# A change to a kernel

A Trainium2 kernel in Tile for eight cores. Each change is traced through the code before it is run; then its result is given, and at the end why.

## The kernel

This version passes the check below. Parts that the changes do not touch are left out, as marked.

~~~python
import ml_dtypes
import numpy as np
from contextlib import ExitStack
import concourse.bass as bass
import concourse.tile as tile
from concourse import mybir
from concourse.masks import make_identity
F32 = mybir.dt.float32
BF = mybir.dt.bfloat16
I32 = mybir.dt.int32
F16 = mybir.dt.float16
ENG = mybir.EngineType
NF = 3776
ACT = mybir.ActivationFunctionType
ALU = mybir.AluOpType
AX = mybir.AxisListType
GROUPS = [list(range(8))]
EPS = 1e-5
def input_shard_spec():
    all8 = (("core_a", "core_b", "hbm"), None)
    spec = {n: all8 for n in ("L0_ffn_W1", "L0_ffn_W3", "L0_ffn_W2", "L1_attn_Wk", "L1_attn_Wv", "L1_attn_Wr", "L1_attn_Wo")}
    spec["L0_attn_x"] = ("core_a", None, None)
    return spec
def _hadamard(n):
    h = np.ones((1, 1), np.float32)
    while h.shape[0] < n:
        h = np.block([[h, h], [h, -h]])
    return h
def _steps():
    m = np.zeros((128, 224), np.float32)
    for p in range(128):
        c = p % 32 + 1
        m[p, 96 + c] = 1.0
        if c == 32:
            m[p, 96 + c:] = 1.0
    return m
def _thresholds():
    c = (np.arange(128) % 32 + 1)[:, None]
    return np.tile(np.where(c > np.arange(32)[None, :], -1e30, 0.0).astype(np.float32), (1, 4))
def kernel(tc: tile.TileContext, ins: dict, outs: list) -> None:
    nc = tc.nc
    v, a, g, t, sy = nc.vector, nc.scalar, nc.gpsimd, nc.tensor, nc.sync
    out = outs[0]
    es = ExitStack()
    with es:
        es.enter_context(tc.manual_schedule(engines={ENG.PE, ENG.Activation, ENG.DVE, ENG.SP, ENG.Pool}))
        sb = es.enter_context(tc.sbuf_pool(name="sb", bufs=1))
        wk2 = es.enter_context(tc.sbuf_pool(name="wk2", bufs=2))
        ps = es.enter_context(tc.psum_pool(name="ps", bufs=1))
        def S(shape, dt=BF, name=None):
            return sb.tile(shape, dt, name=name)
        def PG(shape, dt=F32):
            return ps.tile(shape, dt, name="pg", tag="g", bufs=4)
        def PS2(shape, dt=F32):
            return ps.tile(shape, dt, name="ps2", tag="s", bufs=2)
        x_sb = S([128, 4, 256], BF, "x_sb")
        xv = ins["L0_attn_x"][0, :, :].rearrange("(n p) d -> p n d", p=128)
        wkv_n = S([128, 256], BF, "wkv_n")
        def load_nat(name, nm, ob, eng=sy):
            tl = S([128, ob, ins[name].shape[1]], BF, nm)
            eng.dma_start(tl[:], ins[name][:, :].rearrange("(o p) i -> p o i", p=128))
            return tl
        sy.dma_start(x_sb[:, 0:2, :], xv[:, 0:2, :])
        wq_n = load_nat("L0_attn_wq", "wq_n", 2)
        sy.dma_start(x_sb[:, 2:4, :], xv[:, 2:4, :])
        sy.dma_start(wkv_n[0:64, :], ins["L0_attn_wk"][:, :])
        sy.dma_start(wkv_n[64:128, :], ins["L0_attn_wv"][:, :])
        stp_d = nc.inline_tensor(_steps().astype(ml_dtypes.bfloat16))
        thr_d = nc.inline_tensor(_thresholds().astype(ml_dtypes.bfloat16))
        stp = S([128, 224], BF, "stp")
        thr = S([128, 4, 32], BF, "thr")
        sy.dma_start(stp[:], stp_d[:, :])
        sy.dma_start(thr[:].rearrange("p g r -> p (g r)"), thr_d[:, :])
        w13_n = S([128, 2, 256], BF, "w13_n")
        sy.dma_start(w13_n[:, 0, :], ins["L0_ffn_W1"][:, :])
        sy.dma_start(w13_n[:, 1, :], ins["L0_ffn_W3"][:, :])
        w2_n = S([32, 1024], BF, "w2_n")
        sy.dma_start(w2_n[:], ins["L0_ffn_W2"][:, :])
        wt_n = S([32, 4, 256], BF, "wt_n")
        for i, nm in enumerate(("Wk", "Wv", "Wr", "Wo")):
# ... lines 81 to 84 left out
        cols = {}
        def load_col(nm, eng=sy):
            c = S([128, 2], BF, "c_" + nm)
            eng.dma_start(c[:], ins["L1_attn_" + nm][:].rearrange("(k p) -> p k", p=128))
            cols[nm] = c
        for nm in ("tmk", "tmv"):
            load_col(nm)
        wo_n = load_nat("L0_attn_wo", "wo_n", 2)
# ... lines 93 to 100 left out
        wds = S([128, 30, 256], BF, "wds")
        def load_exp(dst, nm):
            srcw = ins[nm][:, :, :].rearrange("e (p k) f -> p e (k f)", k=2)
            for q in range(4):
                sy.dma_start(dst[:, 8 * q:8 * q + 8, :, :].rearrange("p e k f -> p e (k f)"), srcw[:, 8 * q:8 * q + 8, :])
        load_exp(wgs, "L1_ffn_wg")
        def small_loads():
            for nm in ("tmr", "w", "br"):
                load_col(nm, g)
            g.dma_start(bo_r[:], ins["L1_attn_bo"][:].unsqueeze(0))
            for i, nm in enumerate(("u", "bk", "w")):
                g.dma_start(bz_r[i:i + 1, :], ins["L1_attn_" + nm][:].unsqueeze(0))
            g.dma_start(sgn[:], sgn_d[:, :])
            g.dma_start(bv_r[:], ins["L1_attn_bv"][:].unsqueeze(0))
            g.dma_start(gw[:, :, 0:32], ins["L1_ffn_gate_w"][:, :].rearrange("(p k) e -> p k e", k=2))
            g.dma_start(gw[:, :, 32:33], ins["L1_ffn_seg"][:, :].rearrange("(p k) e -> p k e", k=2))
        def late_loads():
            sy.dma_start(sgs[:], ins["L1_ffn_sg"][:, :].rearrange("(p k) f -> p k f", k=2))
            sy.dma_start(sus[:], ins["L1_ffn_su"][:, :].rearrange("(p k) f -> p k f", k=2))
            load_exp(wus, "L1_ffn_wu")
        def last_loads():
            sdv, wdv = ins["L1_ffn_sd"], ins["L1_ffn_wd"][:, :, :].rearrange("e f d -> (e f) d")
            sy.dma_start(wds[:, 0:5, :], sdv[0:640, :].rearrange("(n p) d -> p n d", p=128))
            sy.dma_start(wds[0:64, 5, :], sdv[640:704, :])
            sy.dma_start(wds[64:128, 5, :], wdv[0:64, :])
            for n0, n1 in ((0, 8), (8, 16), (16, 23)):
                sy.dma_start(wds[:, 6 + n0:6 + n1, :],
                             wdv[64 + 128 * n0:64 + 128 * n1, :].rearrange("(n p) d -> p n d", p=128))
            sy.dma_start(wds[0:64, 29, :], wdv[3008:3072, :])
        a.preload_act_table_set("natural_log_exp_and_others")
        ident = S([128, 128], BF, "ident")
        make_identity(nc, ident[:])
        tri = S([128, 128], BF, "tri")
        g.memset(tri[:], 1.0)
        g.affine_select(out=tri[:], in_=tri[:], compare_op=ALU.is_ge, fill=0.0, base=0,
                        pattern=[[1, 128]], channel_multiplier=-1)
        hz = S([128, 32], F32, "hz")
        g.memset(hz[:], 1.0)
        g.memset(hz[:, 0:8:4], 0.0)
        wqT = S([128, 2, 8, 128], BF, "wqT")
        g.memset(wqT[:, :, 4:8, :], 0.0)
        Pb = [S([128, 4, 8, 128], BF, f"P{i}") for i in range(2)]
        wkT = S([128, 2, 2, 128], BF, "wkT")
        V9 = S([128, 4, 8, 9], F16, "V9")
        onesf = S([128, 128], F32, "onesf")
        ones1 = S([1, 128], BF, "ones1")
        sgn_d = nc.inline_tensor(np.repeat(np.array([[1.0], [1.0], [-1.0]], np.float32), 128, axis=1).astype(ml_dtypes.bfloat16))
        sgn = S([3, 128], BF, "sgn")
        epst = S([128, 1], F32, "epst")
        sums = S([128, 4], F32, "sums")
        hr = S([128, 72], F16, "hr")
        C = S([128, 2, 40], F32, "C")
# ... lines 153 to 168 left out
        b4 = (pid // 4) * 4
        isel = S([128, 160], F16, "isel")
        v.tensor_copy(isel[:, 0:128], ident[:])
        v.tensor_copy(isel[:, 128:160], ident[:, bass.ds(j * 32, 32)])
        id16 = isel[:, 0:128]
        ajunk = S([128, 512], BF, "ajunk")
        for P in Pb:
            for kb in range(1, 4):
                g.memset(P[:, kb, :, 0:32 * kb], 0.0)
        def warm(n, cols_=512):
            pw = PG([128, 512], F32)
            for _ in range(n):
                t.matmul(pw[:, 0:cols_], lhsT=zer[:, 0:128], rhs=zer[:, 0:cols_], start=True, stop=True)
        def small(nm):
            return wk2.tile([128, 1], F32, name=nm)
        def rsq(var, eps, tag):
            l = small(tag + "l")
            r = small(tag + "r")
            a.activation(l[:], var, ACT.Ln, bias=eps)
            a.activation(r[:], l[:], ACT.Exp, scale=-0.5)
            return r
        def stats(src, tag):
            st = wk2.tile([128, 6], F32, name=tag + "st")
            mv = wk2.tile([128, 2], F32, name=tag + "mv")
            v.bn_stats(st[:], src)
            v.bn_aggr(mv[:], st[:])
            return mv
        def ln_pair(py, xc, vx, eps, tag, mid=None):
            mv = stats(py, tag)
            r = rsq(mv[:, 1:2], eps, tag + "a")
            yc = wk2.tile([128, 256], F32, name="yc")
            v.tensor_scalar(yc[:], py, mv[:, 0:1], None, ALU.subtract)
            junk = wk2.tile([128, 256], F32, name="junk")
# ... lines 202 to 212 left out
            return xh, xcn, v2
        def to_feature_major(src, dst, step=False, eng=None):
            p = PG([128, 2, 128], F16)
            for k in range(2):
                in_ = src[:, k:256:2] if step else src[:, k * 128:(k + 1) * 128]
                t.transpose(p[:, k, :], in_, id16)
            if eng is v:
                v.tensor_copy(dst, p[:])
            else:
                a.copy(dst, p[:])
        mv4 = S([128, 4, 2], F32, "mv4")
        xh = S([128, 4, 256], F16, "xh")
        xT = S([128, 2, 512], F16, "xT")
        xoT = S([128, 2, 128], F16, "xoT")
        wvT = S([128, 2, 64], BF, "wvT")
        Ksb = S([128, 2, 512], BF, "Ksb")
        Qsb = S([128, 2, 4, 128], BF, "Qsb")
        r4 = []
        pt = {}
        ptile = []
        def ap_kb(kb):
            v.tensor_scalar(xh[:, kb, :], x_sb[:, kb, :], mv4[:, kb, 0:1], r4[kb], ALU.subtract, ALU.mult)
        def tr_kb(kb):
            if kb % 2 == 0:
                ptile.append(PS2([128, 2, 512], F32))
            p = ptile[-1][:, kb % 2, 0:320].rearrange("p (k f) -> p k f", k=2)
            for k in range(2):
                t.matmul(p[:, k, :], lhsT=xh[:, kb, k * 128:(k + 1) * 128], rhs=isel[:], start=True, stop=True)
            pt[kb] = p
        def ev_o(kb):
            v.tensor_copy(xoT[:, :, kb * 32:(kb + 1) * 32], pt[kb][:, :, 128:160])
        def ev_x(kb):
            a.copy(xT[:, :, kb * 128:(kb + 1) * 128], pt[kb][:, :, 0:128])
        def k_proj0():
            p = PG([128, 2, 128], F32)
            for s in range(2):
                for k in range(2):
                    t.matmul(p[:, s, :], lhsT=wkT[:, k, s, :], rhs=xT[:, k, 0:128], start=(k == 0), stop=(k == 1))
            v.tensor_scalar(Ksb[:, :, 0:128], p[:], kb1[:], None, ALU.add)
        def k_proj13():
            for s in range(2):
                p = PG([128, 384], F32)
                for k in range(2):
                    t.matmul(p[:], lhsT=wkT[:, k, s, :], rhs=xT[:, k, 128:512], start=(k == 0), stop=(k == 1))
                if s == 0:
                    v.tensor_scalar(Ksb[:, s, 128:512], p[:], kb1[:], None, ALU.add)
                else:
                    a.activation(Ksb[:, s, 128:512], p[:], ACT.Identity, bias=kb1[:])
        def q_proj(s, eng):
            p = PG([128, 4, 128], F32)
            for gg in range(4):
                for k in range(2):
                    t.matmul(p[:, gg, :], lhsT=wqT[:, k, 4 * s + gg, :], rhs=xoT[:, k, :], start=(k == 0), stop=(k == 1))
            if eng is v:
                v.tensor_copy(Qsb[:, s, :, :], p[:])
            else:
                a.copy(Qsb[:, s, :, :], p[:])
        kb1 = S([128, 1], F32, "kb1")
        v.tensor_reduce(kb1[:], ident[:, 8:128:32], axis=AX.X, op=ALU.add)
        mask = S([128, 32], BF, "mask")
        v.tensor_copy(mask[:], tri[:, bass.ds(j * 32, 32)])
        def wq_prep(s):
            p = PG([128, 2, 128], BF)
            for k in range(2):
                t.transpose(p[:, k, :], wq_n[:, s, k * 128:(k + 1) * 128], ident[:])
            for k in range(2):
                a.activation(wqT[:, k, 4 * s:4 * s + 4, :].rearrange("p g (r w) -> p r g w", w=32)[:, :, :, 0:8],
                             p[:, k, :].rearrange("p (r g d) -> p r g d", g=4, d=8), ACT.Sign)
        def bn(kb):
            st = wk2.tile([128, 6], F32, name="st4", bufs=4)
            v.bn_stats(st[:], x_sb[:, kb, :])
            return st
        lr = S([128, 4], F32, "lr")
        rs4 = S([128, 4], F32, "rs4")
        def rsq2(k0):
            a.activation(lr[:, k0:k0 + 2], mv4[:, k0:k0 + 2, 1], ACT.Ln, bias=epst[:])
            a.activation(rs4[:, k0:k0 + 2], lr[:, k0:k0 + 2], ACT.Exp, scale=-0.5)
        for kb in range(4):
            r4.append(rs4[:, kb:kb + 1])
        warm(8)
        a.activation(ajunk[:], wq_n[:].rearrange("p o i -> p (o i)"), ACT.Abs, accum_out=sums[:, 0:1])
        st0 = bn(0)
        st1 = bn(1)
        v.bn_aggr(mv4[:, 0, :], st0[:])
        v.bn_aggr(mv4[:, 1, :], st1[:])
        rsq2(0)
        st2 = bn(2)
        st3 = bn(3)
        v.bn_aggr(mv4[:, 2, :], st2[:])
        v.bn_aggr(mv4[:, 3, :], st3[:])
        a.activation(ajunk[:, 0:256], wkv_n[:], ACT.Abs, accum_out=sums[:, 3:4])
        pkv = PG([128, 2, 128], BF)
        for k in range(2):
            t.transpose(pkv[:, k, :], wkv_n[:, k * 128:(k + 1) * 128], ident[:])
        rsq2(2)
        ap_kb(0)
        ap_kb(1)
        tr_kb(0)
        tr_kb(1)
        v.tensor_scalar(sums[:, 1:3], hl[:], sums[:, 3:4], None, ALU.mult)
        ap_kb(2)
        ap_kb(3)
        psm = PG([128, 4], F32)
        t.matmul(psm[:, 0:3], lhsT=onesf[:], rhs=sums[:, 0:3], start=True, stop=True)
        wq_prep(0)
        tr_kb(2)
        tr_kb(3)
        a.activation(wkT[:].rearrange("p k s (r w) -> p k (s r) w", w=32)[:, :, :, 0:8],
                     pkv[:, :, 0:64].rearrange("p k (h d) -> p k h d", d=8), ACT.Sign)
        a.activation(wvT[:], pkv[:, :, 64:128], ACT.Sign)
        scl = S([128, 4], F32, "scl")
        v.tensor_scalar(scl[:, 1:3], psm[:, 1:3], 1.0 / 16384, EPS, ALU.mult, ALU.max)
        v.tensor_scalar(scl[:, 0:1], psm[:, 0:1], 1.0 / 65536, EPS, ALU.mult, ALU.max)
        ev_o(0)
        ev_o(1)
        esc = S([128, 1], F32, "esc")
        v.scalar_tensor_tensor(esc[:], scl[:, 0:1], float(1.0 / np.sqrt(8.0)), scl[:, 1:2], ALU.mult, ALU.mult)
        ev_o(2)
        fi = S([1, 1], I32, "fi")
        v.tensor_scalar(fi[:], esc[0:1, :], float(60.0 / 524288), None, ALU.is_gt)
        ev_o(3)
        ev_x(0)
        wq_prep(1)
        for kb in range(1, 4):
            ev_x(kb)
        k_proj0()
        q_proj(0, a)
        q_proj(1, v)
        k_proj13()
        stj = S([128, 128], BF, "stj")
        v.tensor_copy(stj[:], stp[:, bass.ds((3 - j) * 32, 128)])
        flag = nc.values_load(fi[0:1, 0:1], engines=[ENG.PE, ENG.DVE], min_val=0, max_val=1)
        def v_proj():
            p = PG([128, 4, 64], F32)
            for kb in range(4):
                for k in range(2):
                    t.matmul(p[:, kb, :], lhsT=xT[:, k, kb * 128:(kb + 1) * 128], rhs=wvT[:, k, :], start=(k == 0), stop=(k == 1))
            v.tensor_copy(V9[:, :, :, 0:8], p[:].rearrange("p n (h d) -> p n h d", d=8))
        Mk = S([128, 512], F32, "Mk")
        mx = S([128, 2, 4, 4], F32, "mx")
        Lm = S([128, 128], BF, "Lm")
        pslow = PG([128, 512], F32)
        chain = tc.alloc_semaphore("chain")
        with tc.If(flag > 0):
            done = {}
            with tc.tile_critical(name="rowmax", done=done):
                n_ = [0]
                def seq(eng, ins_fn):
                    eng.wait_ge(chain, n_[0])
                    ins_fn().then_inc(chain, 1)
                    n_[0] += 1
                for kb in range(4):
                    seq(v, lambda: v.memset(Lm[:], 0.0))
                    if kb:
                        seq(v, lambda: v.memset(Lm[:, 0:32 * kb], -1e30))
                    seq(v, lambda: v.tensor_scalar(Lm[:, 32 * kb:32 * kb + 32], mask[:], 1e30, -1e30, ALU.mult, ALU.add))
                    seq(t, lambda: t.matmul(pslow[:, 0:128], lhsT=Lm[:], rhs=ident[:], start=True, stop=True))
                    seq(v, lambda: v.tensor_copy(Mk[:, kb * 128:(kb + 1) * 128], pslow[:, 0:128]))
                for s in range(2):
                    for r in range(4):
                        for gg in range(4):
                            seq(t, lambda: t.matmul(pslow[:], lhsT=Qsb[32 * r:32 * r + 9, s, gg, :],
                                                    rhs=Ksb[32 * r:32 * r + 9, s, :], start=True, stop=True,
                                                    tile_position=(32 * r, 0)))
                            seq(v, lambda: v.tensor_tensor(pslow[:], pslow[:], Mk[:], ALU.add))
                            seq(v, lambda: v.tensor_reduce(mx[:, s, r, gg:gg + 1], pslow[:], axis=AX.X, op=ALU.max))
                for s in range(2):
                    for gg in range(4):
                        seq(v, lambda: v.memset(Lm[:], 0.0))
                        seq(v, lambda: v.tensor_scalar(Lm[:, 8:128:32], mx[:, s, :, gg], -1.0, None, ALU.mult))
                        seq(t, lambda: t.matmul(pslow[:, 0:128], lhsT=Lm[:], rhs=ident[:], start=True, stop=True))
                        seq(v, lambda: v.tensor_tensor(Qsb[:, s, gg, :], Qsb[:, s, gg, :], pslow[:, 0:128], ALU.add))
                done[(chain, n_[0])] = [Qsb, mx, Mk, Lm, pslow]
        fill = []
        xr0 = S([128, 256], F32, "xr0")
        xc0 = S([128, 256], F32, "xc0")
        mv0 = S([128, 2], F32, "mv0")
        epsa = S([128, 1], F32, "epsa")
        def f_res():
            px = PG([128, 256], F32)
            for kb in range(4):
                t.matmul(px[32 * kb:32 * kb + 32, :], lhsT=isel[:, 128:160], rhs=x_sb[:, kb, :], start=True, stop=True,
                         tile_position=(0, 32 * kb))
            v.tensor_copy(xr0[:], px[:])
        def f_res2():
            st = wk2.tile([128, 6], F32, name="st0")
            v.bn_stats(st[:], xr0[:])
            v.bn_aggr(mv0[:], st[:])
            v.tensor_scalar(xc0[:], xr0[:], mv0[:, 0:1], None, ALU.subtract)
        def f_voA():
            v.tensor_reduce(sums[:, 3:4], wo_n[:].rearrange("p o i -> p (o i)"), axis=AX.X, op=ALU.add,
                            apply_absolute_value=True)
        def f_vo():
            p = PG([128, 1], F32)
            t.matmul(p[:], lhsT=onesf[:], rhs=sums[:, 3:4], start=True, stop=True)
            v.tensor_scalar(scl[:, 3:4], p[:], 1.0 / 65536, EPS, ALU.mult, ALU.max)
            vo = small("vo")
            v.tensor_tensor(vo[:], scl[:, 2:3], scl[:, 3:4], ALU.mult)
            v.tensor_tensor(vo[:], vo[:], vo[:], ALU.mult)
            v.reciprocal(vo[:], vo[:])
            v.tensor_scalar(epsa[:], vo[:], EPS, None, ALU.mult)
# ... lines 414 to 423 left out
        def f_w2():
# ... lines 425 to 428 left out
            for i, d in enumerate((4, 2, 1)):
                cv = w2f[i][:].rearrange("p (x two d) f -> p x two d f", two=2, d=d)
                nv = w2f[i + 1][:].rearrange("p (x two d) f -> p x two d f", two=2, d=d)
                if d == 4:
                    A_, B_, C_, D_ = cv[:, 0, 0], cv[:, 0, 1], nv[:, 0, 0], nv[:, 0, 1]
                else:
                    A_, B_, C_, D_ = cv[:, :, 0], cv[:, :, 1], nv[:, :, 0], nv[:, :, 1]
                g.tensor_tensor(C_, A_, B_, ALU.add)
                g.tensor_tensor(D_, A_, B_, ALU.subtract)
        def f_w2h():
            p = PG([128, 256], F32)
            t.matmul(p[:], lhsT=had[:], rhs=w2f[3][:].rearrange("p a b -> p (a b)"), start=True, stop=True)
            v.tensor_copy(s2, p[:])
        def f_w13():
            p = PG([128, 2, 2, 128], BF)
            for w in range(2):
                for k in range(2):
                    t.transpose(p[:, w, k, :], w13_n[:, w, k * 128:(k + 1) * 128], ident[:])
            v.tensor_copy(s13, p[:])
        def f_wt():
            p = PG([128, 4, 2, 32], BF)
            for w in range(4):
                for k in range(2):
                    t.transpose(p[:, w, k, :], wt_n[:, w, k * 128:(k + 1) * 128], ident[0:32, 0:32])
            for w in range(2):
                v.tensor_tensor(s4[:, 2 * w:2 * w + 2], p[:, w].unsqueeze(1).to_broadcast([128, 2, 2, 32]),
                                tms[:, 2 * w:2 * w + 2, :].unsqueeze(3).to_broadcast([128, 2, 2, 32]), ALU.mult)
            v.tensor_copy(s4[:, 4:6], p[:, 2:4])
# ... lines 457 to 460 left out
        def consts():
            g.tensor_scalar(n2w[:], cols["w"][:], -2.0, None, ALU.mult)
            g.tensor_scalar(n64w[:], cols["w"][:], -64.0, None, ALU.mult)
            g.tensor_copy(brf[:], cols["br"][:])
            g.tensor_copy(tmr[:], cols["tmr"][:])
        def f_send():
            with tc.collective(replica_groups=GROUPS, shared_outs=[rcv[:]], sems=1) as cc:
                (rs,) = cc.sems
                inc = cc.remote_dma_broadcast_einops(rcv[:], snd[:], remote_sem=rs, repeat="R p f -> S p R f")
                cc.wait_inc(rs, inc, acquire=[rcv[:]])
            sy.dma_start(gate[:], rcv[0:1, 7, 1150:1152])
            late_loads()
            small_loads()
            consts()
        gate = S([1, 2], BF, "gate")
        def W13(w, k, hb):
            return rcv[:, hb, (2 * w + k) * 128:(2 * w + k + 1) * 128]
        def W2P(hi):
            return rcv[:, :, 512 + 32 * hi:512 + 32 * hi + 32].bitcast(F16)
        wts = S([128, 10, 256], BF, "wts")
        def f_wts():
            g.tensor_copy(wts[:].rearrange("p i (r f) -> p r i f", r=8),
                          rcv[:, :, 768:1088].rearrange("p r (i f) -> p r i f", f=32))
        def WTl(i, k, h):
            return wts[:, 2 * i + k, h * 128:(h + 1) * 128]
        def WTr(i, k):
            o = 768 + (2 * i + k) * 32
            return rcv[:, :, o:o + 32]
        po = ps.tile([128, 32, 9], F32, name="po", tag="g", bufs=4)
        groups = [(s, rp) for s in range(2) for rp in range(2)]
        items = [(gi, kb) for gi in range(4) for kb in range(4)]
        sc_t = {}
        def scores(n):
            gi, kb = items[n]
            s, rp = groups[gi]
            nq = 128 - 32 * kb
            pss = PS2([128, 2, 512], F32)
            for r2 in range(2):
                r = 2 * rp + r2
                t.matmul(pss[:, r2, 0:4 * nq].rearrange("p (g q) -> p g q", g=4),
                         lhsT=Ksb[32 * r:32 * r + 9, s, kb * 128:(kb + 1) * 128],
                         rhs=Qsb[32 * r:32 * r + 9, s, :, 32 * kb:128],
                         start=True, stop=False, tile_position=(32 * r, 0))
            for r2 in range(2):
                r = 2 * rp + r2
                t.matmul(pss[:, r2, 0:4 * nq].rearrange("p (g q) -> p g q", g=4)[:, :, 0:32],
                         lhsT=stj[32 * r:32 * r + 32, :], rhs=thr[32 * r:32 * r + 32, :, :],
                         start=False, stop=True, tile_position=(32 * r, 0))
            sc_t[n] = pss
        def softexp(n):
            gi, kb = items[n]
            nq = 128 - 32 * kb
            P = Pb[gi % 2]
            a.activation(P[:, kb, :, 32 * kb:128].rearrange("p (r g) q -> p r g q", r=2),
                         sc_t[n][:, :, 0:4 * nq].rearrange("p r (g q) -> p r g q", g=4), ACT.Exp, scale=esc[:])
        def av(n):
            gi, kb = items[n]
            s, rp = groups[gi]
            h0 = s * 16 + rp * 8
            P = Pb[gi % 2]
            for h in range(h0, h0 + 8):
                t.matmul(po[:, h, :], lhsT=P[:, kb, h - h0, :], rhs=V9[:, kb, h // 4, :], start=(n == 0 and h == h0),
                         stop=(n == 15 and h == h0 + 7))
        fillers = {0: [v_proj, f_w2], 1: [f_w13], 2: [f_wt], 4: [f_voA], 6: [f_w2h, f_send, f_wts], 8: [f_res], 9: [f_res2], 10: [f_vo]}
        scores(0)
        scores(1)
        for n in range(16):
            softexp(n)
            if n + 2 < 16:
                scores(n + 2)
            if n > 0:
                av(n - 1)
            for f in fillers.get(n, []):
                f()
        woT = S([128, 2, 256], BF, "woT")
        pwo = PG([128, 2, 256], BF)
        for k in range(2):
            for s in range(2):
                t.transpose(pwo[:, k, s * 128:(s + 1) * 128], wo_n[:, s, k * 128:(k + 1) * 128], ident[:])
        a.activation(woT[:], pwo[:], ACT.Sign)
        av(15)
        warm(2)
        rec = S([128, 32], F32, "rec")
        v.reciprocal(rec[:], po[:, :, 8])
        at = S([128, 32, 8], F16, "at")
        v.tensor_tensor(at[:], po[:, :, 0:8], rec[:].unsqueeze(2).to_broadcast([128, 32, 8]), ALU.mult)
        atT = S([128, 2, 128], F16, "atT")
        to_feature_major(at[:].rearrange("p h d -> p (h d)"), atT[:])
        warm(1)
        py = PG([128, 256], F32)
        for k in range(2):
            t.matmul(py[:], lhsT=atT[:, k, :], rhs=woT[:, k, :], start=(k == 0), stop=(k == 1))
        warm(6)
        xh1, xc1, v1_ = ln_pair(py[:], xc0[:], mv0[:, 1:2], epsa[:], "n1")
        a.preload_act_table(ACT.Silu)
# ... lines 556 to 558 left out
        for half in range(2):
# ... lines 560 to 565 left out
            for q in range(2):
                sl = wk2.tile([128, 2, 128], F32, name="sl", bufs=4)
# ... lines 568 to 571 left out
        py = PG([128, 256], F32)
# ... lines 573 to 577 left out
        XP = S([128, 2, 4, 33], F16, "XP")
# ... lines 579 to 613 left out
        D = S([128, 2, 2, 128], F32, "D")
# ... lines 615 to 637 left out
        A = S([128, 2, 256], F32, "A")
# ... lines 639 to 687 left out
        py = PG([128, 256], F32)
# ... lines 689 to 706 left out
        def gate_up(ci):
            kind, o, w = chunks[ci]
            if ci == 2:
                pgu = (PG([128, 512], F32), PG([128, 512], F32))
            else:
                pt_ = PS2([128, 2, 512], F32)
                pgu = (pt_[:, 0], pt_[:, 1])
            for wi, (we, ws) in enumerate(((wgs, sgs), (wus, sus))):
                for k in range(2):
                    rhs = ws[:, k, o:o + w] if kind == "s" else we[:, o:o + w // 96, k, :]
                    t.matmul(pgu[wi][:, 0:w], lhsT=xT3[:, k, :], rhs=rhs, start=(k == 0), stop=(k == 1))
            pgus[ci] = pgu
        h_all = S([128, NF], BF, "h_all")
        s1s = {}
        def silu(ci):
            w = chunks[ci][2]
            s1 = wk2.tile([128, 480], F32, name="s1", bufs=3)
            a.activation(s1[:, 0:w], pgus[ci][0][:, 0:w], ACT.Silu)
            s1s[ci] = s1
        def muls(ci):
            kind, o, w = chunks[ci]
            pu, s1 = pgus[ci][1], s1s[ci]
            if kind == "s":
                v.scalar_tensor_tensor(h_all[:, offs[ci]:offs[ci] + w], pu[:, 0:w], sig[:], s1[:, 0:w], ALU.mult, ALU.mult)
            else:
                for i in range(w // 96):
                    v.scalar_tensor_tensor(h_all[:, offs[ci] + 96 * i:offs[ci] + 96 * i + 96], pu[:, 96 * i:96 * i + 96],
                                           cw[:, o + i:o + i + 1], s1[:, 96 * i:96 * i + 96], ALU.mult, ALU.mult)
        tgroups = [(b, min(4, 30 - b)) for b in range(0, 30, 4)]
        hTs = {}
        def trans(ti, dve=False):
            b0, nb = tgroups[ti]
            p = PG([128, 4, 128], BF)
            hTm = wk2.tile([128, 4, 128], BF, name="hTm", bufs=3)
# ... lines 741 to 750 left out
        def down(ti):
            b0, nb = tgroups[ti]
            for i in range(nb):
                m = min(128, NF - (b0 + i) * 128)
                t.matmul(pacc[:], lhsT=hTs[ti][0:m, i, :], rhs=wds[0:m, b0 + i, :], start=(ti == 0 and i == 0),
                         stop=(ti == len(tgroups) - 1 and i == nb - 1))
# ... lines 757 to 813 left out
        yc = wk2.tile([128, 256], F32, name="yc")
# ... lines 815 to 829 left out
~~~

## The check

Each version is built for the chip and then run in the instruction-level simulator with its race detector on. The run must end, and the outputs must be finite and agree with the reference within bounds. A version can fail by a data race, a semaphore race, a deadlock, NaN or inf, wrong values, a read of memory that it has not written, or a refusal by the build. The simulator fills memory that was never written with NaN and refuses most reads of bytes that still belong to an earlier tile. Tile gives a tile its slot at its first write; tiles of one tag take their slots in the order in which the code first writes them, while other ready work may be reordered; a deadlock over slots is found when the kernel is built.

## Change 1, to the kernel above

~~~diff
--- before.py
+++ after.py
@@ -26,17 +26,6 @@
     while h.shape[0] < n:
         h = np.block([[h, h], [h, -h]])
     return h
-def _steps():
-    m = np.zeros((128, 224), np.float32)
-    for p in range(128):
-        c = p % 32 + 1
-        m[p, 96 + c] = 1.0
-        if c == 32:
-            m[p, 96 + c:] = 1.0
-    return m
-def _thresholds():
-    c = (np.arange(128) % 32 + 1)[:, None]
-    return np.tile(np.where(c > np.arange(32)[None, :], -1e30, 0.0).astype(np.float32), (1, 4))
 def kernel(tc: tile.TileContext, ins: dict, outs: list) -> None:
     nc = tc.nc
     v, a, g, t, sy = nc.vector, nc.scalar, nc.gpsimd, nc.tensor, nc.sync
@@ -61,16 +50,10 @@
             eng.dma_start(tl[:], ins[name][:, :].rearrange("(o p) i -> p o i", p=128))
             return tl
         sy.dma_start(x_sb[:, 0:2, :], xv[:, 0:2, :])
+        sy.dma_start(x_sb[:, 2:4, :], xv[:, 2:4, :])
         wq_n = load_nat("L0_attn_wq", "wq_n", 2)
-        sy.dma_start(x_sb[:, 2:4, :], xv[:, 2:4, :])
         sy.dma_start(wkv_n[0:64, :], ins["L0_attn_wk"][:, :])
         sy.dma_start(wkv_n[64:128, :], ins["L0_attn_wv"][:, :])
-        stp_d = nc.inline_tensor(_steps().astype(ml_dtypes.bfloat16))
-        thr_d = nc.inline_tensor(_thresholds().astype(ml_dtypes.bfloat16))
-        stp = S([128, 224], BF, "stp")
-        thr = S([128, 4, 32], BF, "thr")
-        sy.dma_start(stp[:], stp_d[:, :])
-        sy.dma_start(thr[:].rearrange("p g r -> p (g r)"), thr_d[:, :])
         w13_n = S([128, 2, 256], BF, "w13_n")
         sy.dma_start(w13_n[:, 0, :], ins["L0_ffn_W1"][:, :])
         sy.dma_start(w13_n[:, 1, :], ins["L0_ffn_W3"][:, :])
@@ -103,6 +86,10 @@
             srcw = ins[nm][:, :, :].rearrange("e (p k) f -> p e (k f)", k=2)
             for q in range(4):
                 sy.dma_start(dst[:, 8 * q:8 * q + 8, :, :].rearrange("p e k f -> p e (k f)"), srcw[:, 8 * q:8 * q + 8, :])
+        xr0 = S([128, 256], BF, "xr0")
+        js = sy.partition_id() % 4
+        for m in range(4):
+            sy.dma_start(xr0[32 * m:32 * m + 32, :], ins["L0_attn_x"][0, bass.ds(js * 32 + 128 * m, 32), :])
         load_exp(wgs, "L1_ffn_wg")
         def small_loads():
             for nm in ("tmr", "w", "br"):
@@ -131,7 +118,7 @@
         ident = S([128, 128], BF, "ident")
         make_identity(nc, ident[:])
         tri = S([128, 128], BF, "tri")
-        g.memset(tri[:], 1.0)
+        g.memset(tri[:], 3e38)
         g.affine_select(out=tri[:], in_=tri[:], compare_op=ALU.is_ge, fill=0.0, base=0,
                         pattern=[[1, 128]], channel_multiplier=-1)
         hz = S([128, 32], F32, "hz")
@@ -139,7 +126,7 @@
         g.memset(hz[:, 0:8:4], 0.0)
         wqT = S([128, 2, 8, 128], BF, "wqT")
         g.memset(wqT[:, :, 4:8, :], 0.0)
-        Pb = [S([128, 4, 8, 128], BF, f"P{i}") for i in range(2)]
+        Pb = [[S([128, 8, 128], BF, f"Pa{i}"), S([128, 8, 128], BF, f"Pb{i}"), S([128, 8, 96], BF, f"Pc{i}")] for i in range(2)]
         wkT = S([128, 2, 2, 128], BF, "wkT")
         V9 = S([128, 4, 8, 9], F16, "V9")
         onesf = S([128, 128], F32, "onesf")
@@ -173,8 +160,7 @@
         id16 = isel[:, 0:128]
         ajunk = S([128, 512], BF, "ajunk")
         for P in Pb:
-            for kb in range(1, 4):
-                g.memset(P[:, kb, :, 0:32 * kb], 0.0)
+            g.memset(P[1][:, :, 0:32], 0.0)
         def warm(n, cols_=512):
             pw = PG([128, 512], F32)
             for _ in range(n):
@@ -222,62 +208,55 @@
                 a.copy(dst, p[:])
         mv4 = S([128, 4, 2], F32, "mv4")
         xh = S([128, 4, 256], F16, "xh")
-        xT = S([128, 2, 512], F16, "xT")
-        xoT = S([128, 2, 128], F16, "xoT")
+        xT = S([128, 2, 4, 160], F16, "xT")
         wvT = S([128, 2, 64], BF, "wvT")
         Ksb = S([128, 2, 512], BF, "Ksb")
         Qsb = S([128, 2, 4, 128], BF, "Qsb")
-        r4 = []
         pt = {}
         ptile = []
         def ap_kb(kb):
-            v.tensor_scalar(xh[:, kb, :], x_sb[:, kb, :], mv4[:, kb, 0:1], r4[kb], ALU.subtract, ALU.mult)
+            v.tensor_scalar(xh[:, kb, :], x_sb[:, kb, :], mv4[:, kb, 0:1], rs4[:, kb:kb + 1], ALU.subtract, ALU.mult)
         def tr_kb(kb):
-            if kb % 2 == 0:
+            if kb < 2:
                 ptile.append(PS2([128, 2, 512], F32))
-            p = ptile[-1][:, kb % 2, 0:320].rearrange("p (k f) -> p k f", k=2)
+            p = ptile[kb % 2][:, kb // 2, 0:320].rearrange("p (k f) -> p k f", k=2)
             for k in range(2):
                 t.matmul(p[:, k, :], lhsT=xh[:, kb, k * 128:(k + 1) * 128], rhs=isel[:], start=True, stop=True)
             pt[kb] = p
-        def ev_o(kb):
-            v.tensor_copy(xoT[:, :, kb * 32:(kb + 1) * 32], pt[kb][:, :, 128:160])
-        def ev_x(kb):
-            a.copy(xT[:, :, kb * 128:(kb + 1) * 128], pt[kb][:, :, 0:128])
-        def k_proj0():
-            p = PG([128, 2, 128], F32)
-            for s in range(2):
-                for k in range(2):
-                    t.matmul(p[:, s, :], lhsT=wkT[:, k, s, :], rhs=xT[:, k, 0:128], start=(k == 0), stop=(k == 1))
-            v.tensor_scalar(Ksb[:, :, 0:128], p[:], kb1[:], None, ALU.add)
-        def k_proj13():
-            for s in range(2):
-                p = PG([128, 384], F32)
-                for k in range(2):
-                    t.matmul(p[:], lhsT=wkT[:, k, s, :], rhs=xT[:, k, 128:512], start=(k == 0), stop=(k == 1))
-                if s == 0:
-                    v.tensor_scalar(Ksb[:, s, 128:512], p[:], kb1[:], None, ALU.add)
-                else:
-                    a.activation(Ksb[:, s, 128:512], p[:], ACT.Identity, bias=kb1[:])
+        def ev(kb, eng):
+            (v.tensor_copy if eng is v else a.copy)(xT[:, :, kb, :], pt[kb])
+        def k_proj(s, b0, b1, eng):
+            p = PG([128, 512], F32)
+            n = 128 * (b1 - b0)
+            for k in range(2):
+                t.matmul(p[:, 0:n].rearrange("p (b c) -> p b c", c=128), lhsT=wkT[:, k, s, :], rhs=xT[:, k, b0:b1, 0:128],
+                         start=(k == 0), stop=(k == 1))
+            dst = Ksb[:, s, 128 * b0:128 * b1]
+            if eng is v:
+                v.tensor_scalar(dst, p[:, 0:n], kb1[:], None, ALU.add)
+            else:
+                a.activation(dst, p[:, 0:n], ACT.Identity, bias=kb1[:])
         def q_proj(s, eng):
             p = PG([128, 4, 128], F32)
             for gg in range(4):
                 for k in range(2):
-                    t.matmul(p[:, gg, :], lhsT=wqT[:, k, 4 * s + gg, :], rhs=xoT[:, k, :], start=(k == 0), stop=(k == 1))
-            if eng is v:
-                v.tensor_copy(Qsb[:, s, :, :], p[:])
-            else:
-                a.copy(Qsb[:, s, :, :], p[:])
+                    t.matmul(p[:, gg, :].rearrange("p (m r) -> p m r", r=32), lhsT=wqT[:, k, 4 * s + gg, :],
+                             rhs=xT[:, k, :, 128:160], start=(k == 0), stop=(k == 1))
+            (v.tensor_copy if eng is v else a.copy)(Qsb[:, s, :, :], p[:])
         kb1 = S([128, 1], F32, "kb1")
         v.tensor_reduce(kb1[:], ident[:, 8:128:32], axis=AX.X, op=ALU.add)
         mask = S([128, 32], BF, "mask")
         v.tensor_copy(mask[:], tri[:, bass.ds(j * 32, 32)])
-        def wq_prep(s):
+        pwq = {}
+        def wq_tr(s):
             p = PG([128, 2, 128], BF)
             for k in range(2):
                 t.transpose(p[:, k, :], wq_n[:, s, k * 128:(k + 1) * 128], ident[:])
+            pwq[s] = p
+        def wq_sign(s):
             for k in range(2):
                 a.activation(wqT[:, k, 4 * s:4 * s + 4, :].rearrange("p g (r w) -> p r g w", w=32)[:, :, :, 0:8],
-                             p[:, k, :].rearrange("p (r g d) -> p r g d", g=4, d=8), ACT.Sign)
+                             pwq[s][:, k, :].rearrange("p (r g d) -> p r g d", g=4, d=8), ACT.Sign)
         def bn(kb):
             st = wk2.tile([128, 6], F32, name="st4", bufs=4)
             v.bn_stats(st[:], x_sb[:, kb, :])
@@ -287,88 +266,73 @@
         def rsq2(k0):
             a.activation(lr[:, k0:k0 + 2], mv4[:, k0:k0 + 2, 1], ACT.Ln, bias=epst[:])
             a.activation(rs4[:, k0:k0 + 2], lr[:, k0:k0 + 2], ACT.Exp, scale=-0.5)
-        for kb in range(4):
-            r4.append(rs4[:, kb:kb + 1])
-        warm(8)
+        warm(7)
         a.activation(ajunk[:], wq_n[:].rearrange("p o i -> p (o i)"), ACT.Abs, accum_out=sums[:, 0:1])
-        st0 = bn(0)
-        st1 = bn(1)
-        v.bn_aggr(mv4[:, 0, :], st0[:])
-        v.bn_aggr(mv4[:, 1, :], st1[:])
+        for k0 in (0, 2):
+            sts = [bn(k0), bn(k0 + 1)]
+            for i in range(2):
+                v.bn_aggr(mv4[:, k0 + i, :], sts[i][:])
         rsq2(0)
-        st2 = bn(2)
-        st3 = bn(3)
-        v.bn_aggr(mv4[:, 2, :], st2[:])
-        v.bn_aggr(mv4[:, 3, :], st3[:])
-        a.activation(ajunk[:, 0:256], wkv_n[:], ACT.Abs, accum_out=sums[:, 3:4])
+        rsq2(2)
+        wq_tr(0)
         pkv = PG([128, 2, 128], BF)
         for k in range(2):
             t.transpose(pkv[:, k, :], wkv_n[:, k * 128:(k + 1) * 128], ident[:])
-        rsq2(2)
-        ap_kb(0)
-        ap_kb(1)
-        tr_kb(0)
-        tr_kb(1)
+        wq_tr(1)
+        for kb in range(4):
+            ap_kb(kb)
+            tr_kb(kb)
+        a.activation(wkT[:].rearrange("p k s (r w) -> p k (s r) w", w=32)[:, :, :, 0:8],
+                     pkv[:, :, 0:64].rearrange("p k (h d) -> p k h d", d=8), ACT.Sign)
+        wq_sign(0)
+        ev(0, a)
+        ev(2, a)
+        a.activation(ajunk[:, 0:256], wkv_n[:], ACT.Abs, accum_out=sums[:, 3:4])
+        ev(1, v)
+        ev(3, v)
+        k_proj(0, 0, 1, v)
+        wq_sign(1)
         v.tensor_scalar(sums[:, 1:3], hl[:], sums[:, 3:4], None, ALU.mult)
-        ap_kb(2)
-        ap_kb(3)
+        q_proj(0, a)
         psm = PG([128, 4], F32)
         t.matmul(psm[:, 0:3], lhsT=onesf[:], rhs=sums[:, 0:3], start=True, stop=True)
-        wq_prep(0)
-        tr_kb(2)
-        tr_kb(3)
-        a.activation(wkT[:].rearrange("p k s (r w) -> p k (s r) w", w=32)[:, :, :, 0:8],
-                     pkv[:, :, 0:64].rearrange("p k (h d) -> p k h d", d=8), ACT.Sign)
-        a.activation(wvT[:], pkv[:, :, 64:128], ACT.Sign)
         scl = S([128, 4], F32, "scl")
         v.tensor_scalar(scl[:, 1:3], psm[:, 1:3], 1.0 / 16384, EPS, ALU.mult, ALU.max)
         v.tensor_scalar(scl[:, 0:1], psm[:, 0:1], 1.0 / 65536, EPS, ALU.mult, ALU.max)
-        ev_o(0)
-        ev_o(1)
         esc = S([128, 1], F32, "esc")
         v.scalar_tensor_tensor(esc[:], scl[:, 0:1], float(1.0 / np.sqrt(8.0)), scl[:, 1:2], ALU.mult, ALU.mult)
-        ev_o(2)
         fi = S([1, 1], I32, "fi")
         v.tensor_scalar(fi[:], esc[0:1, :], float(60.0 / 524288), None, ALU.is_gt)
-        ev_o(3)
-        ev_x(0)
-        wq_prep(1)
-        for kb in range(1, 4):
-            ev_x(kb)
-        k_proj0()
-        q_proj(0, a)
-        q_proj(1, v)
-        k_proj13()
-        stj = S([128, 128], BF, "stj")
-        v.tensor_copy(stj[:], stp[:, bass.ds((3 - j) * 32, 128)])
+        k_proj(0, 1, 4, v)
+        a.activation(wvT[:], pkv[:, :, 64:128], ACT.Sign)
         flag = nc.values_load(fi[0:1, 0:1], engines=[ENG.PE, ENG.DVE], min_val=0, max_val=1)
         def v_proj():
             p = PG([128, 4, 64], F32)
             for kb in range(4):
                 for k in range(2):
-                    t.matmul(p[:, kb, :], lhsT=xT[:, k, kb * 128:(kb + 1) * 128], rhs=wvT[:, k, :], start=(k == 0), stop=(k == 1))
+                    t.matmul(p[:, kb, :], lhsT=xT[:, k, kb, 0:128], rhs=wvT[:, k, :], start=(k == 0), stop=(k == 1))
             v.tensor_copy(V9[:, :, :, 0:8], p[:].rearrange("p n (h d) -> p n h d", d=8))
         Mk = S([128, 512], F32, "Mk")
         mx = S([128, 2, 4, 4], F32, "mx")
         Lm = S([128, 128], BF, "Lm")
-        pslow = PG([128, 512], F32)
-        chain = tc.alloc_semaphore("chain")
-        with tc.If(flag > 0):
-            done = {}
-            with tc.tile_critical(name="rowmax", done=done):
-                n_ = [0]
-                def seq(eng, ins_fn):
-                    eng.wait_ge(chain, n_[0])
-                    ins_fn().then_inc(chain, 1)
-                    n_[0] += 1
-                for kb in range(4):
-                    seq(v, lambda: v.memset(Lm[:], 0.0))
-                    if kb:
-                        seq(v, lambda: v.memset(Lm[:, 0:32 * kb], -1e30))
-                    seq(v, lambda: v.tensor_scalar(Lm[:, 32 * kb:32 * kb + 32], mask[:], 1e30, -1e30, ALU.mult, ALU.add))
-                    seq(t, lambda: t.matmul(pslow[:, 0:128], lhsT=Lm[:], rhs=ident[:], start=True, stop=True))
-                    seq(v, lambda: v.tensor_copy(Mk[:, kb * 128:(kb + 1) * 128], pslow[:, 0:128]))
-                for s in range(2):
+        def row_max(s):
+            chain = tc.alloc_semaphore(f"chain{s}")
+            n_ = [0]
+            def seq(eng, ins_fn):
+                eng.wait_ge(chain, n_[0])
+                ins_fn().then_inc(chain, 1)
+                n_[0] += 1
+            pslow = PG([128, 512], F32)
+            with tc.If(flag > 0):
+                done = {}
+                with tc.tile_critical(name=f"rowmax{s}", done=done):
+                    for kb in range(4 if s == 0 else 0):
+                        seq(v, lambda: v.memset(Lm[:], 0.0))
+                        if kb:
+                            seq(v, lambda: v.memset(Lm[:, 0:32 * kb], -1e30))
+                        seq(v, lambda: v.tensor_scalar(Lm[:, 32 * kb:32 * kb + 32], mask[:], 0.5, -1e30, ALU.is_lt, ALU.mult))
+                        seq(t, lambda: t.matmul(pslow[:, 0:128], lhsT=Lm[:], rhs=ident[:], start=True, stop=True))
+                        seq(v, lambda: v.tensor_copy(Mk[:, kb * 128:(kb + 1) * 128], pslow[:, 0:128]))
                     for r in range(4):
                         for gg in range(4):
                             seq(t, lambda: t.matmul(pslow[:], lhsT=Qsb[32 * r:32 * r + 9, s, gg, :],
@@ -376,24 +340,17 @@
                                                     tile_position=(32 * r, 0)))
                             seq(v, lambda: v.tensor_tensor(pslow[:], pslow[:], Mk[:], ALU.add))
                             seq(v, lambda: v.tensor_reduce(mx[:, s, r, gg:gg + 1], pslow[:], axis=AX.X, op=ALU.max))
-                for s in range(2):
                     for gg in range(4):
                         seq(v, lambda: v.memset(Lm[:], 0.0))
                         seq(v, lambda: v.tensor_scalar(Lm[:, 8:128:32], mx[:, s, :, gg], -1.0, None, ALU.mult))
                         seq(t, lambda: t.matmul(pslow[:, 0:128], lhsT=Lm[:], rhs=ident[:], start=True, stop=True))
                         seq(v, lambda: v.tensor_tensor(Qsb[:, s, gg, :], Qsb[:, s, gg, :], pslow[:, 0:128], ALU.add))
-                done[(chain, n_[0])] = [Qsb, mx, Mk, Lm, pslow]
+                    done[(chain, n_[0])] = [Qsb, Ksb, mx, Mk, Lm, pslow, ident] + ([mask] if s == 0 else [])
+        row_max(0)
         fill = []
-        xr0 = S([128, 256], F32, "xr0")
         xc0 = S([128, 256], F32, "xc0")
         mv0 = S([128, 2], F32, "mv0")
         epsa = S([128, 1], F32, "epsa")
-        def f_res():
-            px = PG([128, 256], F32)
-            for kb in range(4):
-                t.matmul(px[32 * kb:32 * kb + 32, :], lhsT=isel[:, 128:160], rhs=x_sb[:, kb, :], start=True, stop=True,
-                         tile_position=(0, 32 * kb))
-            v.tensor_copy(xr0[:], px[:])
         def f_res2():
             st = wk2.tile([128, 6], F32, name="st0")
             v.bn_stats(st[:], xr0[:])
@@ -486,66 +443,91 @@
         def WTr(i, k):
             o = 768 + (2 * i + k) * 32
             return rcv[:, :, o:o + 32]
-        po = ps.tile([128, 32, 9], F32, name="po", tag="g", bufs=4)
-        groups = [(s, rp) for s in range(2) for rp in range(2)]
-        items = [(gi, kb) for gi in range(4) for kb in range(4)]
+        po = {}
+        groups = [(s, gp) for s in range(2) for gp in range(2)]
+        items = [(gi, it) for gi in range(4) for it in range(3)]
         sc_t = {}
+        parts = [[(0, 0, 128)], [(1, 32, 96)], [(2, 64, 64), (3, 96, 32)]]
         def scores(n):
-            gi, kb = items[n]
-            s, rp = groups[gi]
-            nq = 128 - 32 * kb
-            pss = PS2([128, 2, 512], F32)
-            for r2 in range(2):
-                r = 2 * rp + r2
-                t.matmul(pss[:, r2, 0:4 * nq].rearrange("p (g q) -> p g q", g=4),
-                         lhsT=Ksb[32 * r:32 * r + 9, s, kb * 128:(kb + 1) * 128],
-                         rhs=Qsb[32 * r:32 * r + 9, s, :, 32 * kb:128],
-                         start=True, stop=False, tile_position=(32 * r, 0))
-            for r2 in range(2):
-                r = 2 * rp + r2
-                t.matmul(pss[:, r2, 0:4 * nq].rearrange("p (g q) -> p g q", g=4)[:, :, 0:32],
-                         lhsT=stj[32 * r:32 * r + 32, :], rhs=thr[32 * r:32 * r + 32, :, :],
-                         start=False, stop=True, tile_position=(32 * r, 0))
+            gi, it = items[n]
+            s, gp = groups[gi]
+            pss = PS2([128, 4, 256], F32)
+            o = 0
+            w = sum(x_[2] for x_ in parts[it])
+            for kb, q0, nq in parts[it]:
+                for r in range(4):
+                    t.matmul(pss[:, r, 0:2 * w].rearrange("p (g q) -> p g q", g=2)[:, :, o:o + nq],
+                             lhsT=Ksb[32 * r:32 * r + 9, s, kb * 128:(kb + 1) * 128],
+                             rhs=Qsb[32 * r:32 * r + 9, s, 2 * gp:2 * gp + 2, q0:128],
+                             start=True, stop=True, tile_position=(32 * r, 0))
+                o += nq
             sc_t[n] = pss
         def softexp(n):
-            gi, kb = items[n]
-            nq = 128 - 32 * kb
-            P = Pb[gi % 2]
-            a.activation(P[:, kb, :, 32 * kb:128].rearrange("p (r g) q -> p r g q", r=2),
-                         sc_t[n][:, :, 0:4 * nq].rearrange("p r (g q) -> p r g q", g=4), ACT.Exp, scale=esc[:])
+            gi, it = items[n]
+            w = (128, 96, 96)[it]
+            P = Pb[gi % 2][it]
+            o = (0, 32, 0)[it]
+            a.activation(P[:, :, o:o + w].rearrange("p (r g) q -> p r g q", r=4),
+                         sc_t[n][:, :, 0:2 * w].rearrange("p r (g q) -> p r g q", g=2), ACT.Exp, scale=esc[:])
+            if it < 2:
+                d = P[:, :, o:o + 32]
+                v.tensor_tensor(d, d, mask[:].unsqueeze(1).to_broadcast([128, 8, 32]), ALU.min)
+            else:
+                for c in (0, 64):
+                    d = P[:, :, c:c + 32]
+                    v.tensor_tensor(d, d, mask[:].unsqueeze(1).to_broadcast([128, 8, 32]), ALU.min)
         def av(n):
-            gi, kb = items[n]
-            s, rp = groups[gi]
-            h0 = s * 16 + rp * 8
-            P = Pb[gi % 2]
-            for h in range(h0, h0 + 8):
-                t.matmul(po[:, h, :], lhsT=P[:, kb, h - h0, :], rhs=V9[:, kb, h // 4, :], start=(n == 0 and h == h0),
-                         stop=(n == 15 and h == h0 + 7))
-        fillers = {0: [v_proj, f_w2], 1: [f_w13], 2: [f_wt], 4: [f_voA], 6: [f_w2h, f_send, f_wts], 8: [f_res], 9: [f_res2], 10: [f_vo]}
+            gi, it = items[n]
+            s, gp = groups[gi]
+            if n % 6 == 0:
+                po[s] = ps.tile([128, 4, 4, 9], F32, name="po", tag="g", bufs=4)
+            P = Pb[gi % 2][it]
+            for h in range(8):
+                r, gg = h // 2, 2 * gp + h % 2
+                if it < 2:
+                    t.matmul(po[s][:, r, gg, :], lhsT=P[:, h, :], rhs=V9[:, it, 4 * s + r, :], start=(n % 6 == 0 and h == 0), stop=False)
+                else:
+                    t.matmul(po[s][64:128, r, gg, :], lhsT=P[:, h, 0:64], rhs=V9[:, 2, 4 * s + r, :], start=False, stop=False,
+                             tile_position=(0, 64))
+                    t.matmul(po[s][96:128, r, gg, :], lhsT=P[:, h, 64:96], rhs=V9[:, 3, 4 * s + r, :], start=False,
+                             stop=(n % 6 == 5 and h == 7), tile_position=(0, 96))
+        at = S([128, 2, 16, 8], F16, "at")
+        atT = S([128, 2, 128], F16, "atT")
+        pat = {}
+        def norm(s):
+            rec = wk2.tile([128, 16], F32, name="rec")
+            pv_ = po[s][:].rearrange("p r g e -> p (r g) e")
+            v.reciprocal(rec[:], pv_[:, :, 8])
+            v.tensor_tensor(at[:, s], pv_[:, :, 0:8], rec[:].unsqueeze(2).to_broadcast([128, 16, 8]), ALU.mult)
+        def norm_t(s):
+            p = PG([128, 128], F16)
+            t.transpose(p[:], at[:, s].rearrange("p h d -> p (h d)"), id16)
+            v.tensor_copy(atT[:, s, :], p[:])
+        woT = S([128, 2, 256], BF, "woT")
+        pwo = {}
+        def f_wo():
+            pwo[0] = PG([128, 2, 256], BF)
+            for k in range(2):
+                for s in range(2):
+                    t.transpose(pwo[0][:, k, s * 128:(s + 1) * 128], wo_n[:, s, k * 128:(k + 1) * 128], ident[:])
+        fillers = {0: [v_proj, lambda: q_proj(1, v)], 1: [lambda: k_proj(1, 0, 4, v)], 2: [f_w2, f_w13],
+                   3: [f_wt, lambda: row_max(1)], 4: [f_voA],
+                   5: [f_w2h, f_send, f_wts], 6: [f_res2], 7: [lambda: norm(0), f_vo], 8: [lambda: norm_t(0)], 10: [f_wo]}
         scores(0)
         scores(1)
-        for n in range(16):
+        for n in range(12):
             softexp(n)
-            if n + 2 < 16:
+            if n + 2 < 12:
                 scores(n + 2)
             if n > 0:
                 av(n - 1)
             for f in fillers.get(n, []):
                 f()
-        woT = S([128, 2, 256], BF, "woT")
-        pwo = PG([128, 2, 256], BF)
-        for k in range(2):
-            for s in range(2):
-                t.transpose(pwo[:, k, s * 128:(s + 1) * 128], wo_n[:, s, k * 128:(k + 1) * 128], ident[:])
-        a.activation(woT[:], pwo[:], ACT.Sign)
-        av(15)
+        a.activation(woT[:], pwo[0][:], ACT.Sign)
+        av(11)
         warm(2)
-        rec = S([128, 32], F32, "rec")
-        v.reciprocal(rec[:], po[:, :, 8])
-        at = S([128, 32, 8], F16, "at")
-        v.tensor_tensor(at[:], po[:, :, 0:8], rec[:].unsqueeze(2).to_broadcast([128, 32, 8]), ALU.mult)
-        atT = S([128, 2, 128], F16, "atT")
-        to_feature_major(at[:].rearrange("p h d -> p (h d)"), atT[:])
+        norm(1)
+        norm_t(1)
         warm(1)
         py = PG([128, 256], F32)
         for k in range(2):
~~~

### Trace

1. Hunks, in order.
 - `_steps`, `_thresholds`, `stp`, `thr`, `stj` go. The second x load moves ahead of `wq_n`.
 - `xr0` becomes a bf16 SBUF tile, loaded by four DMAs at `js * 32 + 128 * m`.
 - `tri` is filled with 3e38. `Pb` becomes three tiles per parity: [128,8,128], [128,8,128], [128,8,96].
 - `xT` becomes [128,2,4,160] and absorbs `xoT`. `tr_kb` interleaves two `ps2` tiles. `k_proj0` and `k_proj13` become one `k_proj(s, b0, b1, eng)`, and `wq_prep` is split.
 - The prologue is reordered over tag "g" (4 slots).
 - `row_max(s)` replaces the single critical section, with one semaphore per s.
 - `scores`, `softexp`, `av` run 12 items. `pss` is [128,4,256] F32 on tag "s". `po` is one tile per s.
 - `norm`, `norm_t`, `f_wo` and the fillers are rearranged.

2. `xr0`. Before, `f_res` selected row 128*kb + 32*j + r through `isel[:, 128:160]`. Now partitions 32m..32m+31 take x rows `js*32 + 128*m` onward, 32 of them. With `js = partition_id % 4`, the last row is 96+384+31 = 511, inside 512. The definition of `j` is left out, though it indexes the same `ident` slice. All 128 partitions are written before `bn_stats(st[:], xr0[:])`, and Tile orders DMA against read.

3. Does the 3e38 mask survive bf16? The bf16 maximum is about 3.39e38, so it is finite. `ALU.min` keeps an allowed exponential and turns a masked one into 0. In `row_max`, `is_lt 0.5` then `* -1e30` gives 0 for allowed and -1e30 for masked entries, as before.

4. Prologue slots on "g": warm, `pwq[0]`, `pkv`, `pwq[1]` fill four. `k_proj(0,0,1)` takes warm's slot once the PE is done. `q_proj(0)` needs `pwq[0]` released, which `wq_sign(0)` does earlier on ACT. If `psm` waits for `pkv`, the release is the `wvT` activation. That instruction follows `q_proj(0, a)`'s copy on ACT and needs nothing from `psm`. No cycle arises. Tag "s" holds two 2-bank tiles, so 4 + 4 = 8 banks, as before.

5. `tr_kb`: kb 0 and 2 go to `ptile[0]` banks 0 and 1, kb 1 and 3 to `ptile[1]`. Each product is 2*160 = 320 floats, under 512. `ev` copies [128,2,160] into `xT[:, :, kb, :]`, so columns 128:160 hold the query rows that `q_proj` reads. `k_proj(0,0,1)` and `(0,1,4)` cover `Ksb[:,0]` fully before `row_max(0)`.

6. Does s = 1 arrive in time? `q_proj(1, v)` runs at filler 0, `k_proj(1,0,4,v)` at 1, `row_max(1)` at 3. Item 6, the first with s = 1, is scored at n = 4 (`scores(n + 2)`). Trip n = 3 scores item 5, still s = 0. The order holds.

7. `scores`, by hand. `pss = PS2([128, 4, 256], F32)` is 4096 bytes, two 2 KiB banks. Slice r starts at byte 1024*r, so r = 0 and r = 1 share the first bank, r = 2 and r = 3 the second. For n = 0, w = 128 and each matmul writes 256 floats at `pss[:, r, 0:256]`, on all 128 partitions. The matmuls carry `tile_position=(32 * r, 0)` with operands on partitions 32r..32r+8, so r = 0 is row tile 0 and r = 1 is row tile 32.

8. Is anything ordering r = 0's write before r = 1's? Before, `pss` was [128, 2, 512] and r2 picked a whole bank, so the two row tiles never shared one; the follow-up `thr` matmul into a bank used that bank's own row tile. Now the loop `for r in range(4)` issues row tiles 0 and 32 back to back into one bank and all four quadrants. Both are on PE, so only queue order stands between them; no semaphore is waited on between the two. The Trainium skill's tensor-engine page says matmuls in distinct row groups run concurrently, starting about 4 ns apart; starting and completing in program order does not separate them. Its PSUM page says different row tiles may not access one bank at the same time, that software must synchronize them, and that such writes raise a collision. Tile serializes two engines on a bank, but gives two TensorE instructions queue order only. Disjoint columns do not help, since the conflict is by bank and quadrant.

9. The other trips repeat it. Item 1 (w = 96) writes 192 floats per r, at the same 1 KiB spacing. Item 2 writes kb 2 at o = 0 and kb 3 at o = 64; within each kb, r = 0,1 share a bank again. Item 11 is like item 2. `row_max` also walks row tiles into one bank, yet there `eng.wait_ge(chain, n_[0])` with a DVE read between separates them.

10. Remaining places. `start=True` per score matmul has no accumulation to lose. In `av`, item 0 starts with all 128 partitions, clearing the bank's bits; items 1 and 2 add. P[1] columns 0:32 are zeroed by `g.memset(P[1][:, :, 0:32], 0.0)`. For item 2, `po[s][64:128]` takes P columns 0:64 and `po[s][96:128]` takes 64:96, both with all rows in use, so those two share a row group. `V9` index 4s+r agrees with head 16s+4r+gg. `norm(0)` at n = 7 follows `av(5)` at n = 6. `f_w2` and `ln_pair` are partly left out and are not judged.

11. Weighing. Masks, slots, head order and the split row maximum hold on paper. The shared bank in `scores` occurs on every trip from item 0, before any output depends on it, and nothing in the loop orders the row tiles. The forecast is a PSUM bank conflict between concurrent TensorE writes, reported as a race at the first scores. The remaining doubt is whether the detector models row tiles of one engine.

Verdict before the run: it fails with a data race (chance of passing: 27 in 100).

### Result

The version failed with a data race.

~~~text
concourse.bass_interp.WorkerRaceCondition: Worker process crashed during simulation: 1 (exit code 1), 2 (exit code 1), 3 (exit code 1), 4 (exit code 1), 5 (exit code 1), 6 (exit code 1), 7 (exit code 1), 8 (exit code 1)
Worker 1 raised bass_rust.PsumBankConflict: PSUM bank conflict (core 0): PE WRITE(ps2_511) and the earlier PE WRITE(ps2_511) both use PSUM bank 4, partitions 0-31, and nothing orders them: the earlier instruction is PE instruction #69 and engine PE is only synchronized with PE instructions through #67. PSUM collision: two Tensor Engine matmuls from different row tiles (stationary operands at SBUF partitions 0 and 32, tiling mode 32x128) write the same PSUM bank quadrant (partitions 0-127 and 0-127) without ordering. The PE array runs different row tiles of one tiling mode concurrently; on trn2 [cut]
Prior Instruction I-512 :  PE Matmult wait:S[Activation_88]>=14 out=[dt.float32@ps2_511_set:[[1024, 128], [1, 256]]] in=[dt.bfloat16@Qsb_209_set:[[1024, 9], [1, 256]], dt.bfloat16@Ksb_208_set:[[1024, 9], [1, 128]]] start_tensor_calc=True stop_tensor_calc=True tile_size=(32, 128) tile_position=(0, 0) ldweights=False  layer=timed_kernel
Current Instruction I-513 :  PE Matmult out=[dt.float32@ps2_511_set+256:[[1024, 128], [1, 256]]] in=[dt.bfloat16@Qsb_209_set+32768:[[1024, 9], [1, 256]], dt.bfloat16@Ksb_208_set+32768:[[1024, 9], [1, 128]]] start_tensor_calc=True stop_tensor_calc=True tile_size=(32, 128) tile_position=(32, 0) ldweights=False  layer=timed_kernel
Prior Instruction Traceback:
File "kernel.py", line 516, in kernel
scores(0)
File "kernel.py", line 459, in scores
t.matmul(pss[:, r, 0:2 * w].rearrange("p (g q) -> p g q", g=2)[:, :, o:o + nq],
~~~

## Trying a fix

Steps 7 and 8 found it: PE #69 writes `ps2_511` at +256 from row tile 32, unordered against the write from row tile 0 in bank 4. A repair must give each row tile its own bank; grouping by row pair does so within two banks.

~~~diff
--- before.py
+++ after.py
@@ -445,5 +445,5 @@
             return rcv[:, :, o:o + 32]
         po = {}
-        groups = [(s, gp) for s in range(2) for gp in range(2)]
+        groups = [(s, rp) for s in range(2) for rp in range(2)]
         items = [(gi, it) for gi in range(4) for it in range(3)]
         sc_t = {}
@@ -451,13 +451,14 @@
         def scores(n):
             gi, it = items[n]
-            s, gp = groups[gi]
-            pss = PS2([128, 4, 256], F32)
+            s, rp = groups[gi]
+            pss = PS2([128, 2, 512], F32)
             o = 0
             w = sum(x_[2] for x_ in parts[it])
             for kb, q0, nq in parts[it]:
-                for r in range(4):
-                    t.matmul(pss[:, r, 0:2 * w].rearrange("p (g q) -> p g q", g=2)[:, :, o:o + nq],
+                for r2 in range(2):
+                    r = 2 * rp + r2
+                    t.matmul(pss[:, r2, 0:4 * w].rearrange("p (g q) -> p g q", g=4)[:, :, o:o + nq],
                              lhsT=Ksb[32 * r:32 * r + 9, s, kb * 128:(kb + 1) * 128],
-                             rhs=Qsb[32 * r:32 * r + 9, s, 2 * gp:2 * gp + 2, q0:128],
+                             rhs=Qsb[32 * r:32 * r + 9, s, :, q0:128],
                              start=True, stop=True, tile_position=(32 * r, 0))
                 o += nq
@@ -468,6 +469,6 @@
             P = Pb[gi % 2][it]
             o = (0, 32, 0)[it]
-            a.activation(P[:, :, o:o + w].rearrange("p (r g) q -> p r g q", r=4),
-                         sc_t[n][:, :, 0:2 * w].rearrange("p r (g q) -> p r g q", g=2), ACT.Exp, scale=esc[:])
+            a.activation(P[:, :, o:o + w].rearrange("p (r g) q -> p r g q", r=2),
+                         sc_t[n][:, :, 0:4 * w].rearrange("p r (g q) -> p r g q", g=4), ACT.Exp, scale=esc[:])
             if it < 2:
                 d = P[:, :, o:o + 32]
@@ -479,10 +480,10 @@
         def av(n):
             gi, it = items[n]
-            s, gp = groups[gi]
+            s, rp = groups[gi]
             if n % 6 == 0:
                 po[s] = ps.tile([128, 4, 4, 9], F32, name="po", tag="g", bufs=4)
             P = Pb[gi % 2][it]
             for h in range(8):
-                r, gg = h // 2, 2 * gp + h % 2
+                r, gg = 2 * rp + h // 4, h % 4
                 if it < 2:
                     t.matmul(po[s][:, r, gg, :], lhsT=P[:, h, :], rhs=V9[:, it, 4 * s + r, :], start=(n % 6 == 0 and h == 0), stop=False)
~~~

Each bank of `pss` now takes one row tile, in item 2 for both key blocks. Four heads of 128, 96 or 64 + 32 queries need at most 512 floats, exactly one bank. `softexp` and `av` use the same head order, and each s still spans six items, so `norm(s)` sees complete sums. The slot count is unchanged. The doubt is a second fault hidden behind the first scores, in the reordered fillers, the split row maximum or left-out uses of `tri`. Chance of passing: 77 in 100.

The patched version stopped with an error in the simulator.

~~~text
concourse.bass_interp.WorkerFailure: Worker process crashed during simulation: 1 (exit code 1), 2 (exit code 1), 3 (exit code 1), 4 (exit code 1), 5 (exit code 1), 6 (exit code 1), 7 (exit code 1), 8 (exit code 1)
Worker 1 raised RuntimeError: Attempt to read from psum tensor po_549 but that data is in the middle of an accumulation group.
(The other workers' errors are in this exception's `raised`, and on stderr.)
~~~

### A second try, on top of the first

The bank conflict is gone, and a second fault of the change, hidden behind it, shows: a read of `po_549` inside an open accumulation group. In `av`, `start` is set once per s, on a matmul over all 128 partitions. The only `stop` sits on the last matmul of item 5 or 11, which writes `po[s][96:128]`. Partitions 0-95 therefore never get a stop before `norm(s)` reads the whole tile; the version before stopped with a 128-partition matmul. Probably `norm(0)` makes the read, being first. A repair can end each group with a stop that covers every quadrant. An early stop in item 4 or 10 would leave later accumulation behind it. Holding back that item's head 7, written from `Pb[gi % 2][1]`, until after the partial writes gives one full-height closing matmul with the same sum.

~~~diff
--- before.py
+++ after.py
@@ -484,5 +484,5 @@
                 po[s] = ps.tile([128, 4, 4, 9], F32, name="po", tag="g", bufs=4)
             P = Pb[gi % 2][it]
-            for h in range(8):
+            for h in range(7 if n % 6 == 4 else 8):
                 r, gg = 2 * rp + h // 4, h % 4
                 if it < 2:
@@ -492,5 +492,7 @@
                              tile_position=(0, 64))
                     t.matmul(po[s][96:128, r, gg, :], lhsT=P[:, h, 64:96], rhs=V9[:, 3, 4 * s + r, :], start=False,
-                             stop=(n % 6 == 5 and h == 7), tile_position=(0, 96))
+                             stop=False, tile_position=(0, 96))
+            if n % 6 == 5:
+                t.matmul(po[s][:, 3, 3, :], lhsT=Pb[gi % 2][1][:, 7, :], rhs=V9[:, 1, 4 * s + 3, :], start=False, stop=True)
         at = S([128, 2, 16, 8], F16, "at")
         atT = S([128, 2, 128], F16, "atT")
~~~

Each s now opens and closes with a matmul over all 128 partitions of the bank, and nothing follows the stop. The held-back product belongs to r = 3, gg = 3, whose column already holds key block 0, so it adds. Its probability tile is next overwritten two groups later, or not at all, and Tile orders that. No slot or count changes. What remains is a numeric or race fault in the later fillers or left-out lines. Chance of passing: 82 in 100.

The patched version passed the check.

The run confirms both repairs together, in the simulator only: the row pairs remove the bank overlap, and the full-height stop closes all four quadrants. Together they cure what was reported; the second changes only the order of one product and the flags. The two-head grouping by `gp` is given up. In the first try's cause, "PE #69 writes `ps2_511` at +256 from row tile 32" is false: #69 is the prior write, I-512, from row tile 0 without an offset. I-513 writes at +256. That a repair "must give each row tile its own bank" is too strict: a semaphore wait between the writes of the two row tiles would order them as well.

## Why change 1 failed

The rule for the first fault comes from the Trainium skill's PSUM page: different row tiles may not write one bank at the same time, and software must order them. The old `scores` was protected by `pss[:, r2, ...]`, a whole bank per row tile.

The second fault has its own rule. The simulator refuses a read of PSUM in the middle of an accumulation group, and here a stop has to reach every quadrant that is read. In `av` the start covered 128 partitions but the stop only 32. The old `po` was protected because all its matmuls, the one with `stop` included, wrote 128 partitions.

On a chip the two differ. The PSUM page measured the first as error 1004 from 4 fp32 columns per matmul up, and here each writes at least 64. For the second it says that `last_mm` has no observable effect and that a synchronised read of a partial sum is allowed; the products due had all been issued before `norm(s)`, so the missing stop alone would not change the values. For that fault the second patch only satisfies the simulator's check. This kernel was not run on a chip.

The trace in hindsight. Steps 7 and 8 decided the first failure.

Step 10 looked at `av` for its start and its row groups and missed the other end of the group: `stop` was set only on a matmul into `po[s][96:128]`. Step 11's summary that masks, slots and head order hold left the stop out as well.

The first result settles step 11's doubt: the detector does model row tiles of one engine. The pass of the patched version agrees with steps 4 to 6 and with the masks of step 3, but tests none of those hunks alone. Step 2 rested on the left-out definition of `j`.

To carry over. When a PSUM tile of TensorE outputs is re-cut so that a slice is smaller than 2 KiB, check whether matmuls with different row positions in `tile_position` now write one bank in the same 32-partition quadrant with no wait between them; disjoint columns do not separate them. When an accumulation is cut into matmuls over fewer partitions, check also that every quadrant that is read has been closed by a stop, as the simulator requires.
